# A change to a kernel

A Trainium2 kernel in Tile for eight cores. Each change is traced through the code before it is run; then its result is given, and at the end why.

## The inputs

From the reference program:

~~~python
kernel_name = 'mk_macaron_d1_jaxref_r8_84b541'
_drawn_inputs = setup_float32
def setup_float32(seed: int=0):
    np.random.seed(seed)
    _w = jnp.asarray
    def _L0_attn_setup():
        import jax, jax.numpy as jnp
        import numpy as np
        B, T, C = (64, 32, 128)
        N_HEAD, HEAD_SIZE, KV_RANK = (16, 64, 128)
        BLOCK_SIZE = 32
        key = jax.random.key(0)
        ks = jax.random.split(key, 5)
        HD = N_HEAD * HEAD_SIZE
        def init(k, shape):
            fan_in = shape[0]
            bound = 1.0 / np.sqrt(fan_in)
            return jax.random.uniform(k, shape, jnp.float32, -bound, bound)
        return {'x': jax.random.normal(ks[0], (B, T, C), jnp.float32), 'w_kv_down': init(ks[1], (C, KV_RANK)), 'w_kv_up': init(ks[2], (KV_RANK, 2 * HD)), 'w_q': init(ks[3], (C, HD)), 'w_out': init(ks[4], (HD, C))}
    _L0_attn_in = _L0_attn_setup()
    def _L0_ffn_setup():
        import jax, jax.numpy as jnp
        import numpy as np
        import math
        MAX_NORM = 0.95
        CURVATURE = 1.0
        TOP_K = 2
        EPS = 1e-07
        def _project_to_ball(x):
            norm = jnp.clip(jnp.linalg.norm(x, axis=-1, keepdims=True), EPS, None)
            scale = jnp.where(norm > MAX_NORM, MAX_NORM / norm, jnp.ones_like(norm))
            return x * scale
        key = jax.random.key(0)
        ks = jax.random.split(key, 8)
        B, N, D, E, F = (2, 256, 128, 8, 512)
        x = jax.random.normal(ks[0], (B, N, D), dtype=jnp.float32)
        c = jax.random.normal(ks[1], (E, D), dtype=jnp.float32)
        centroids = c / jnp.linalg.norm(c, axis=-1, keepdims=True) * 0.5
        Wp = jax.random.normal(ks[2], (D, D), dtype=jnp.float32) * 0.02
        bp = jnp.zeros((D,), dtype=jnp.float32)
        W1 = jax.random.normal(ks[3], (E, D, F), dtype=jnp.float32) * 0.02
        b1 = jnp.zeros((E, F), dtype=jnp.float32)
        W2 = jax.random.normal(ks[4], (E, F, D), dtype=jnp.float32) * 0.02
        b2 = jnp.zeros((E, D), dtype=jnp.float32)
        return {'x': x, 'centroids': centroids, 'Wp': Wp, 'bp': bp, 'W1': W1, 'b1': b1, 'W2': W2, 'b2': b2}
    _L0_ffn_in = _L0_ffn_setup()
    _d = {'L0_attn_x': _L0_attn_in['x'], 'L0_attn_w_kv_down': _L0_attn_in['w_kv_down'], 'L0_attn_w_kv_up': _L0_attn_in['w_kv_up'], 'L0_attn_w_q': _L0_attn_in['w_q'], 'L0_attn_w_out': _L0_attn_in['w_out'], 'L0_ffn_centroids': _L0_ffn_in['centroids'], 'L0_ffn_Wp': _L0_ffn_in['Wp'], 'L0_ffn_bp': _L0_ffn_in['bp'], 'L0_ffn_W1': _L0_ffn_in['W1'], 'L0_ffn_b1': _L0_ffn_in['b1'], 'L0_ffn_W2': _L0_ffn_in['W2'], 'L0_ffn_b2': _L0_ffn_in['b2']}
    _x0 = _d['L0_attn_x']
    _d['L0_attn_x'] = jax.random.normal(jax.random.fold_in(jax.random.key(0), 1), (16, 256, 128), dtype=_x0.dtype)
    del _x0
    return _d
def setup_float32(seed=0):
    import zlib
    import numpy as np
    out = dict(_drawn_inputs(seed))
    spreads = {'L0_ffn_bp': (0.0, 0.1), 'L0_ffn_b1': (0.0, 0.44), 'L0_ffn_b2': (0.0, 0.1)}
    factors = {'L0_attn_w_q': 7.938}
    for name, (base, spread) in spreads.items():
        noise = np.random.default_rng([zlib.crc32(name.encode()), seed]).standard_normal(out[name].shape)
        drawn = base * np.exp(spread * noise) if base else spread * noise
        out[name] = jnp.asarray(drawn.astype(out[name].dtype))
    for name, factor in factors.items():
        out[name] = (out[name] * factor).astype(out[name].dtype)
    return out
def setup_inputs():
    return {k: jnp.asarray(v).astype(jnp.bfloat16) for k, v in setup_float32(0).items()}
~~~

## The kernel

This version passes the check below. Parts that the changes do not touch are left out, as marked.

~~~python
from concourse import mybir, bass
AF = mybir.ActivationFunctionType
ALU = mybir.AluOpType
AX = mybir.AxisListType
BF = mybir.dt.bfloat16
# ... lines 6 to 48 stand in the diff
def kernel(tc, ins, outs):
    nc = tc.nc
    PSUM = bass.MemoryType.PSUM
    with (
        tc.tile_pool(name="const", bufs=1) as C,
        tc.tile_pool(name="psml", bufs=8, space=PSUM) as PS,
    ):
        pieces = define(tc, ins, outs, C, {"s": PS})
        order = ORDER or range(len(pieces))
        assert sorted(i % 1000 for i in order) == list(range(len(pieces)))
        E = mybir.EngineType
        with tc.manual_schedule(engines={E.PE, E.Activation, E.DVE, E.Pool, E.SP}):
            for i in order:
                p = pieces[i % 1000]
                (p["alt"][2] if i >= 1000 else p["fn"])()
def define(tc, ins, outs, C, pools):
    nc = tc.nc
    x, out = ins["L0_attn_x"], outs[0]
    V, G, A, PE = nc.vector, nc.gpsimd, nc.scalar, nc.tensor
    pieces, T = [], {}
    def op(eng, cost, fn, r=(), w=(), alloc=None, k=1.0, tbl=None, alt=None):
        pieces.append(dict(eng=eng, cost=cost, fn=fn, r=tuple(r), w=tuple(w), alloc=alloc, k=k, tbl=tbl, alt=alt))
    def copy(eng, act, dve, dst, src, r, w):
        both = {"ACT": ("ACT", act, lambda: A.copy(dst, src())), "DVE": ("DVE", dve, lambda: V.tensor_copy(dst, src()))}
        op(*both[eng], r=r, w=w, alt=both["DVE" if eng == "ACT" else "ACT"])
    def either(cost, fn, r, w, pool=190):
        op("DVE", cost, lambda: fn(V), r=r, w=w, alt=("Pool", pool, lambda: fn(G)))
    def shared(shape, dt, key):
        if key not in T:
            T[key] = C.tile(shape, dt, name=key)
        return T[key]
    def psum(tag, key, shape, dt=F32):
        T[key] = pools[tag].tile(shape, dt, name=key, tag=tag)
        return T[key]
# ... lines 83 to 85 left out
    w2 = C.tile([128, 8, 4, 128], BF, name="w2")
# ... lines 87 to 89 left out
    b2 = C.tile([128, 128], BF, name="b2")
# ... lines 91 to 97 left out
    ident = C.tile([128, 128], BF, name="ident")
# ... lines 99 to 109 left out
    x2 = [C.tile([128, 2, 128], F32, name=f"x2_{b}") for b in range(2)]
    fin = [C.tile([128, 2, 128], BF, name=f"fin{b}") for b in range(2)]
    every = [C.tile([128, 8, 2, 128], BF, name=f"every{b}") for b in range(2)]
# ... lines 113 to 115 left out
    def load(dst, src, key, took, r=()):
        at[0] += 380
        at[1] = max(at[1], at[0] + 650) + took
        op("SP", 380, lambda: nc.sync.dma_start(dst, src), r=r, w=[key], k=at[1] + 900)
# ... lines 120 to 127 left out
    def load_w2(e):
        load(
            w2[:, e : e + 2].rearrange("p e c d -> p e (c d)"),
            ins["L0_ffn_W2"][e : e + 2].rearrange("e (p c) d -> p e (c d)", c=4), f"w2_{e}", 800,
# ... lines 132 to 135 left out
    load(
        w1p[127:128].rearrange("o e p c -> o e (p c)"), ins["L0_ffn_b1"][:, :].unsqueeze(0), "b1", 20
# ... lines 138 to 141 left out
    load(wpg[127:128, 0:128], ins["L0_ffn_bp"][:].unsqueeze(0), "bp", 20)
# ... lines 143 to 147 left out
    load(b2[0:8], ins["L0_ffn_b2"][:, :], "b2", 20, ["b2z"])
# ... lines 149 to 153 left out
    op("DVE", 75, lambda: V.memset(b2[:], 0.0), w=["b2z"])
    op("ACT", 100, lambda: A.activation(warm[:], warm[:], AF.Gelu), r=["warm"], w=["warm2"], tbl="gelu")
    op("DVE", 140, lambda: V.memset(ident[:], 1.0), w=["id0"])
# ... lines 157 to 166 left out
    op(
        "Pool", 230,
        lambda: G.affine_select(
            out=ident[:], in_=ident[:], pattern=[[-1, 128]], compare_op=ALU.is_equal,
            fill=0.0, base=0, channel_multiplier=1,
        ), r=["id0"], w=["ident"],
    )
    op(
        "Pool", 230,
        lambda: G.affine_select(
            out=fold[:], in_=ident[:], pattern=[[0, 128]], compare_op=ALU.is_ge,
            fill=-1.0, base=126, channel_multiplier=-1,
        ), r=["ident"], w=["fold"],
    )
    op("DVE", 70, lambda: V.tensor_copy(identf[:], ident[0:8, 0:8]), r=["ident"], w=["identf"])
    for c, base in ((0, 65), (1, 1)):
        op(
            "Pool", 400,
            lambda c=c, base=base: G.affine_select(
                out=eq[:, c].rearrange("p (a q) -> p a q", a=2), in_=eq[:, c].rearrange("p (a q) -> p a q", a=2),
                pattern=[[0, 2], [1, 128]], compare_op=ALU.is_equal, fill=0.0, base=base, channel_multiplier=-1,
            ), r=["eq0"], w=[f"eq{'AB'[c]}"],
        )
    op(
        "Pool", 400,
        lambda: G.affine_select(
            out=ek[:].rearrange("p (a k) -> p a k", a=4), in_=ek[:].rearrange("p (a k) -> p a k", a=4),
            pattern=[[0, 4], [-1, 64]], compare_op=ALU.is_ge, fill=NEG, base=-65, channel_multiplier=1,
# ... lines 195 to 201 left out
    def warmup():
        ps = psum("s", "pwarm", [128, 512])
        for _ in range(7):
            PE.matmul(ps[:], zrow[:, 0, 0:128], zrow[:].rearrange("p a b -> p (a b)"), start=True, stop=True)
    op("PE", 7 * 512, warmup, r=["z0"], w=["warmup", "pwarm"], alloc=("s", "pwarm"))
    def pad(b):
        for j, (dst, src, nm, need) in enumerate((
            (q2[b][:, 0], eq[:, 0], "q", "eqA"), (q2[b][:, 1], eq[:, 1], "q", "eqR"), (k2[b], ek, "k", "ekO")
        )):
            op(
                "SP", 560,
                lambda dst=dst, src=src: nc.sync.dma_start(
                    dst[64:128], src[64:128].unsqueeze(1).broadcast_to([64, 16, 256])
                ), r=[need, "wo"], w=[f"pad{nm}{b}"], k=18500 + 4500 * b + 1500 * j,
            )
    def layernorm(xt, kx, dst, width, tag, extra=()):
# ... lines 218 to 228 left out
            "Pool", 664, lambda: G.tensor_tensor(rs[:, :, 1], rs[:, :, 0], mhalf[:, 0:2], ALU.pow),
            r=[f"rs{tag}", "mhalf"], w=[f"rp{tag}"],
        )
        for c in range(2):
            either(
                255,
                lambda E, c=c: E.tensor_scalar(
                    dst[:, c, 0:width], xt[:, c, 0:width], mv[:, c, 0:1], rs[:, c, 1:2],
                    ALU.subtract, ALU.mult,
                ), r=[f"rp{tag}", f"mv{tag}", kx], w=[f"xn{tag}"], pool=760,
            )
    def transpose_xn(src, dst_view, tag, kdst, extra=()):
        def tr():
            pt = psum("s", f"pt{tag}", [128, 2, 128], BF)
            for c in range(2):
                PE.transpose(pt[:, c, :], src[:, c, :], ident[:])
        op("PE", 256, tr, r=[f"xn{tag}", "ident", *extra], w=[f"pt{tag}"], alloc=("s", f"pt{tag}"))
        copy("DVE", 265, 205, dst_view, lambda: T[f"pt{tag}"][:], r=[f"pt{tag}"], w=[kdst])
    def ffn_in(i, xsrc, kx):
        layernorm(xsrc, kx, xn1[i], 127, f"f{i}")
# ... lines 249 to 251 left out
    def prep_w1(e):
        def mm():
            ps = psum("s", f"pw{e}", [128, 512])
            PE.matmul(ps[:], fold[:], w1r[:, e, :], start=True, stop=True)
        op("PE", 512, mm, r=["fold", f"w1_{e // 2 * 2}"], w=[f"pw{e}"], alloc=("s", f"pw{e}"))
        dst = w1p[0:127, e].rearrange("d p c -> d (p c)")
        copy("DVE" if e % 2 else "ACT", 478, 598, dst, lambda: T[f"pw{e}"][0:127, :], r=[f"pw{e}"], w=[f"w1p{e}"])
    def prep_gate():
        st = C.tile([8, 6], F32, name="cst")
        mv = C.tile([8, 2], F32, name="cmv")
        sc = C.tile([8, 8], F32, name="csc")
# ... lines 263 to 268 left out
        def mm(key, shape, dt, f):
            def g():
                f(psum("s", key, shape, dt))
            return g
        op("DVE", 203, lambda: V.bn_stats(st[:], cen[:]), r=["cen"], w=["cst"])
        op("DVE", 74, lambda: V.bn_aggr(mv[:], st[:]), r=["cst"], w=["cmv"])
        op(
            "DVE", 130,
            lambda: V.scalar_tensor_tensor(
                sc[:, 0:1], mv[:, 0:1], mv[:, 0:1], mv[:, 1:2], ALU.mult, ALU.add
            ), r=["cmv"], w=["c0"],
        )
        op("DVE", 74, lambda: V.tensor_scalar(sc[:, 1:2], sc[:, 0:1], 128.0, 1e-14, ALU.mult, ALU.max), r=["c0"], w=["c1"])
        op("Pool", 500, lambda: G.tensor_tensor(sc[:, 2:3], sc[:, 1:2], mhalf[0:8, 0:1], ALU.pow), r=["c1", "mhalf"], w=["c2"])
        op("DVE", 74, lambda: V.tensor_scalar(sc[:, 3:4], sc[:, 1:2], 0.95 * 0.95, 0.99, ALU.min, ALU.min), r=["c1"], w=["c3"])
        op("DVE", 130, lambda: V.tensor_scalar(dg[0:8], identf[:], sc[:, 3:4], None, ALU.mult), r=["c3", "identf", "dg0"], w=["cdg"])
        op("DVE", 74, lambda: V.tensor_scalar(sc[:, 4:5], sc[:, 2:3], 0.95, 1.0, ALU.mult, ALU.min), r=["c2"], w=["c4"])
        op("DVE", 200, lambda: V.tensor_scalar(cp[0:8], cen[:], sc[:, 4:5], -2.0, ALU.mult, ALU.mult), r=["c4", "cen", "cp0"], w=["cp"])
        op(
            "PE", 128, mm("pwp", [128, 128], F32, lambda ps: PE.matmul(ps[:], fold[:], wp_raw[:], start=True, stop=True)),
            r=["fold", "wp"], w=["pwp"], alloc=("s", "pwp"),
        )
        copy("DVE", 160, 205, wpg[0:127, 0:128], lambda: T["pwp"][0:127, :], r=["pwp"], w=["wpg"])
        op(
            "PE", 128, mm("pc", [128, 128], BF, lambda ps: PE.transpose(ps[:], cp[:], ident[:])),
            r=["cp", "ident"], w=["pc"], alloc=("s", "pc"),
        )
        copy("DVE", 60, 80, cTb[:], lambda: T["pc"][:, 0:8], r=["pc"], w=["cTb"])
        op(
            "PE", 128, mm("pwt", [128, 128], BF, lambda ps: PE.transpose(ps[:], wpg[:, 0:128], ident[:])),
            r=["wpg", "bp", "ident"], w=["pwt"], alloc=("s", "pwt"),
        )
        copy("DVE", 160, 130, wpt[:], lambda: T["pwt"][:], r=["pwt"], w=["wpt"])
        op(
            "PE", 64, mm("pgm", [128, 8], F32, lambda ps: PE.matmul(ps[:], wpt[:], cTb[:], start=True, stop=True)),
            r=["wpt", "cTb"], w=["pgm"], alloc=("s", "pgm"),
        )
        copy("DVE", 60, 80, wpg[:, 128:136], lambda: T["pgm"][:], r=["pgm"], w=["wpgc"])
        op(
            "PE", 64, mm("pn", [128, 8], F32, lambda ps: PE.matmul(ps[:], onesf[:], dg[:], start=True, stop=True)),
            r=["cdg", "onesf"], w=["pn"], alloc=("s", "pn"),
        )
        copy("DVE", 60, 80, cn2r[:], lambda: T["pn"][:], r=["pn"], w=["cn2r"])
        op("DVE", 80, lambda: V.tensor_scalar(omc[:], cn2r[:], -1.0, 1.0, ALU.mult, ALU.add), r=["cn2r"], w=["omc"])
    def gate(i, xnT):
        n = 2
        one = lambda nm: C.tile([128, n], F32, name=f"g{nm}{i}")
        eight = lambda nm: C.tile([128, n, 8], F32, name=f"g{nm}{i}")
        two = lambda nm: C.tile([128, n, 2], F32, name=f"g{nm}{i}")
        n2, n2c, sc0, sc, xs, dx = (one(k) for k in ("n2", "n2c", "sc0", "sc", "xs", "dx"))
# ... lines 319 to 322 left out
        es, er, dw = (one(k) for k in ("es", "er", "dw"))
        w2e = two("w2e")
        comb = shared([128, n, 128], BF, f"cmb{i % 2}")
        combT = shared([128, n, 128], BF, f"cmbT{i % 2}")
# ... lines 327 to 329 left out
        def mm():
            ps = psum("s", f"pg{i}", [128, 2, 256])
            for c in range(2):
                PE.matmul(ps[:, c, 0:136], xnT[:, c * 128 : (c + 1) * 128], wpg[:], start=True, stop=True)
        op("PE", 272, mm, r=[f"xnT{i}", "wpg", "wpgc", "bp"], w=[f"pg{i}"], alloc=("s", f"pg{i}"))
        for c in range(2):
            junk = shared([128, 128], BF, "junk")
            op(
                "ACT", 250,
                lambda c=c, junk=junk: A.activation(
                    junk[:], T[f"pg{i}"][:, c, 0:128], AF.Square, accum_out=n2[:, c : c + 1]
                ), r=[f"pg{i}"], w=K("n2"),
            )
        copy("DVE", 65, 85, dots[:], lambda: T[f"pg{i}"][:, :, 128:136], r=[f"pg{i}"], w=K("dots"))
        bc8 = lambda t: t.unsqueeze(2).broadcast_to([128, n, 8])
        bcn = lambda t: t[:].unsqueeze(1).broadcast_to([128, n, 8])
        def dv(dst, srcs, fn, cost=80, more=()):
            op("DVE", cost, fn, r=[*K(*srcs), *more], w=K(dst))
        def ei(dst, srcs, fn, more=()):
            either(80, fn, r=[*K(*srcs), *more], w=K(dst))
        ei("n2c", ["n2"], lambda E: E.tensor_scalar(n2c[:], n2[:], 1e-14, None, ALU.max))
        op("Pool", 664, lambda: G.tensor_tensor(sc0[:], n2c[:], mhalf[:, 0:n], ALU.pow), r=[*K("n2c"), "mhalf"], w=K("sc0"))
        ei("xs", ["n2"], lambda E: E.tensor_scalar(xs[:], n2[:], 0.95 * 0.95, 0.99, ALU.min, ALU.min))
        ei("dx", ["xs"], lambda E: E.tensor_scalar(dx[:], xs[:], -1.0, 1.0, ALU.mult, ALU.add))
        ei("sm", ["xs"], lambda E: E.tensor_tensor(sm[:], bcn(cn2r), bc8(xs[:]), ALU.add), more=["cn2r"])
        ei("d0", ["dx"], lambda E: E.tensor_tensor(d0[:], bcn(omc), bc8(dx[:]), ALU.mult), more=["omc"])
        ei("d1", ["d0"], lambda E: E.tensor_scalar(d1[:], d0[:], 1e-7, -0.5, ALU.add, ALU.mult))
        dv("rd", ["d1"], lambda: V.reciprocal(rd[:], d1[:]), cost=170)
        ei("sc", ["sc0"], lambda E: E.tensor_scalar(sc[:], sc0[:], 0.95, 1.0, ALU.mult, ALU.min))
        ei("t0", ["sc", "dots"], lambda E: E.tensor_tensor(t0[:], dots[:], bc8(sc[:]), ALU.mult))
        ei("t1", ["t0", "sm"], lambda E: E.tensor_tensor(t1[:], t0[:], sm[:], ALU.add))
        dv("na", ["t1", "rd"], lambda: V.scalar_tensor_tensor(na[:], t1[:], 0.0, rd[:], ALU.max, ALU.mult))
        for c in range(n):
            dv("v", ["na"], lambda c=c: V.max(v[:, c, :], na[:, c, :]))
        ei("rho", ["v"], lambda E: E.tensor_scalar(rho[:], v[:, :, 0:2], -1.0, 1e-7, ALU.mult, ALU.max))
        dv("rr", ["rho"], lambda: V.scalar_tensor_tensor(rr[:], rho[:], 2.0, rho[:], ALU.add, ALU.mult))
        op("Pool", 984, lambda: G.tensor_tensor(sq[:], rr[:], phalf[:, 0:n, :], ALU.pow), r=[*K("rr"), "phalf"], w=K("sq"))
        dv("ge1", ["na", "v"], lambda: V.tensor_tensor(ge1[:], na[:], bc8(v[:, :, 1]), ALU.is_ge))
        dv("ge0", ["na", "v"], lambda: V.tensor_tensor(ge0[:], na[:], bc8(v[:, :, 0]), ALU.is_ge))
        dv("ex", ["rho", "sq"], lambda: V.scalar_tensor_tensor(ex[:], rho[:], 1.0, sq[:], ALU.add, ALU.add))
        ei("es", ["ex"], lambda E: E.tensor_tensor(es[:], ex[:, :, 0], ex[:, :, 1], ALU.add))
        dv("er", ["es"], lambda: V.reciprocal(er[:], es[:]))
        dv(
            "w2", ["ex", "er"],
            lambda: V.scalar_tensor_tensor(
                w2e[:], ex[:], 0.5, er[:].unsqueeze(2).broadcast_to([128, n, 2]), ALU.mult, ALU.mult
            ),
        )
        ei("dw", ["w2"], lambda E: E.tensor_tensor(dw[:], w2e[:, :, 1], w2e[:, :, 0], ALU.subtract))
        ei("u1", ["ge1", "w2"], lambda E: E.tensor_tensor(u1[:], ge1[:], bc8(w2e[:, :, 0]), ALU.mult))
        ei("u0", ["ge0", "dw"], lambda E: E.tensor_tensor(u0[:], ge0[:], bc8(dw[:]), ALU.mult))
        ei("comb", ["u0", "u1"], lambda E: E.tensor_tensor(comb[:, :, 0:8], u0[:], u1[:], ALU.add), more=[f"cmb0{i % 2}"])
        def tr():
            ps = psum("s", f"pcb{i}", [128, n, 128], BF)
            for c in range(n):
                PE.transpose(ps[:, c, :], comb[:, c, :], ident[:])
        op("PE", 256, tr, r=[*K("comb"), "ident"], w=[f"pcb{i}"], alloc=("s", f"pcb{i}"))
        copy("DVE", 265, 200, combT[:], lambda: T[f"pcb{i}"][:], r=[f"pcb{i}"], w=K("combT"))
        return comb, combT
    def ffn_up(i, xnT, prep=False):
        hs = []
        for e in range(8):
            if prep:
                prep_w1(e)
            h = shared([128, 4, 256], BF, f"hid{i % 2}{e}")
            hs.append(h)
            for u in range(2):
                key = f"ph{i}{e}{u}"
                def mm(e=e, u=u, key=key):
                    ps = psum("s", key, [128, 2, 256])
                    for c in range(2):
                        PE.matmul(ps[:, c, :], w1p[:, e, :, 2 * u + c], xnT[:], start=True, stop=True)
                op("PE", 512, mm, r=[f"w1p{e}", "b1", f"xnT{i}"], w=[key], alloc=("s", key))
                old = [f"hfree{i - 2}{e}"] if i >= 2 else []
                op(
                    "ACT", 478,
                    lambda h=h, u=u, key=key: A.activation(h[:, 2 * u : 2 * u + 2, :], T[key][:], AF.Gelu),
# ... lines 407 to 478 stand in the diff
        xT = C.tile([128, 256], BF, name=f"xaT{b}")
        transpose_xn(xn, xT[:].rearrange("d (p c) -> d c p", c=2), f"a{b}", f"xaT{b}")
        lat = C.tile([128, 256], BF, name=f"lat{b}")
        def mml():
            ps = psum("s", f"pl{b}", [128, 256])
            PE.matmul(ps[:], wkd[:], xT[:], start=True, stop=True)
        op("PE", 256, mml, r=["wkd", f"xaT{b}"], w=[f"pl{b}"], alloc=("s", f"pl{b}"))
        copy("DVE", 265, 332, lat[:], lambda: T[f"pl{b}"][:], r=[f"pl{b}"], w=[f"lat{b}"])
        qT = C.tile([128, 8, 256], BF, name=f"qT{b}")
        kT = C.tile([128, 8, 256], BF, name=f"kT{b}")
        va = vaug[b]
        m = [C.tile([128, 2, 128], BF, name=f"m{b}{g}") for g in range(2)]
        for g in range(2):
            either(140, lambda E, g=g: E.memset(m[g][:], 0.0), r=[], w=[f"mz{b}{g}"], pool=300)
        y = kT[:].rearrange("p j (c t d) -> p c j t d", c=2, t=2)
        yT = qT
        for g in range(2):
            for j in (4 * g, 4 * g + 2):
                for nm, wt, src, ksrc, res in (("q", wq, xT, f"xaT{b}", qT), ("k", wku, lat, f"lat{b}", kT)):
                    key = f"p{nm}{b}{j}"
                    def mm(j=j, wt=wt, src=src, key=key):
                        ps = psum("s", key, [128, 2, 256])
                        for i in range(2):
                            PE.matmul(
                                ps[:, i, :], wt[:, (j + i) * 128 : (j + i + 1) * 128], src[:],
                                start=True, stop=True,
                            )
                    op("PE", 512, mm, r=[ksrc, "wq" if nm == "q" else "wku"], w=[key], alloc=("s", key))
                    copy("ACT", 478, 598, res[:, j : j + 2, :], lambda key=key: T[key][:], r=[key], w=[f"{nm}T{b}{j}"])
            for t in range(2):
                sl, r = slice(8 * g + 4 * t, 8 * g + 4 * t + 4), slice(64 * t, 64 * t + 64)
                op(
                    "SP", 560,
                    lambda g=g, sl=sl, r=r: nc.sync.dma_start(
                        q2[b][0:64, :, sl, :],
                        qT[r, 4 * g : 4 * g + 4, :].unsqueeze(1).broadcast_to([64, 2, 4, 256]),
# ... lines 515 to 521 left out
            for t in range(2):
# ... lines 523 to 529 left out
                def mm0(g=g, t=t, s0=s0, diag=diag):
                    ps = psum("s", f"p0{b}{g}{t}", [128, 4, 128])
                    for i in range(4):
                        diag(ps[:, i, :], s0 + i, 0, 0)
                qk = [f"padq{b}", f"padk{b}"] + [f"{nm}2{b}{g}{t}" for nm in "qk"]
                op("PE", 512, mm0, r=qk, w=[f"p0{b}{g}{t}"], alloc=("s", f"p0{b}{g}{t}"))
                op(
                    "DVE", 598,
                    lambda g=g, t=t: V.tensor_reduce(m[g][:, 0, 4 * t : 4 * t + 4], T[f"p0{b}{g}{t}"][:], AX.X, ALU.max),
                    r=[f"p0{b}{g}{t}", f"mz{b}{g}"], w=[f"m{b}{g}"],
                )
                for u in range(2):
                    key = f"p1{b}{g}{t}{u}"
                    def mm1(s1=s0 + 2 * u, key=key, diag=diag):
                        ps = psum("s", key, [128, 2, 256])
# ... lines 545 to 550 left out
                    op(
                        "PE", 512, mm1, w=[key], alloc=("s", key), r=qk, k=0.75,
                    )
                    op(
                        "DVE", 598,
                        lambda s1=4 * t + 2 * u, g=g, key=key: V.tensor_reduce(m[g][:, 1, s1 : s1 + 2], T[key][:], AX.X, ALU.max),
                        r=[key, f"mz{b}{g}"], w=[f"m{b}{g}"],
                    )
            def mmt(g=g):
                ps = psum("s", f"pm{b}{g}", [128, 2, 128], BF)
                for qc in range(2):
                    PE.transpose(ps[:, qc, :], m[g][:, qc, :], ident[:])
            op("PE", 256, mmt, r=[f"m{b}{g}", "ident"], w=[f"pm{b}{g}"], alloc=("s", f"pm{b}{g}"))
            mT = C.tile([8, 256], BF, name=f"mT{b}{g}")
            pmv = lambda g=g: T[f"pm{b}{g}"][0:8].rearrange("s c q -> s (c q)")
            op(
                "DVE", 200, lambda mT=mT, pmv=pmv: V.tensor_scalar(mT[:], pmv(), -1.0, None, ALU.mult),
                r=[f"pm{b}{g}"], w=[f"mT{b}{g}"],
                alt=("ACT", 265, lambda mT=mT, pmv=pmv: A.activation(mT[:], pmv(), AF.Copy, scale=-1.0)),
# ... lines 570 to 574 left out
            for kc in range(2):
                key = f"pv{b}{kc}{g}"
                def mmv(kc=kc, g=g, key=key):
                    ps = psum("s", key, [128, 512])
# ... lines 579 to 582 left out
                op("PE", 512, mmv, r=[f"lat{b}", "wku"], w=[key], alloc=("s", key))
                copy(
                    "ACT", 478, 598, va[:, kc, g * 8 : (g + 1) * 8, 0:64],
                    lambda key=key: T[key][:].rearrange("p (h d) -> p h d", d=64),
                    r=[key, f"vone{b}"], w=[f"va{b}{g}"],
                )
        for g in range(2):
            pts = {}
            for t in (2, 0, 1):
                nh = 8 if t == 2 else 4
                pT = shared([128, 4, 256], BF, f"hid{b}{3 * g + t}")[:].rearrange("p a b -> p (a b)")
                pts[t] = pT.rearrange("k (h q) -> k h q", h=nh)
                for u in range(2):
                    key = f"st{b}{g}{t}{u}"
                    pv = pts[t][:, u * nh // 2 : (u + 1) * nh // 2, :]
                    def mms(key=key, nh=nh, g=g, t=t, u=u):
                        ps = psum("s", key, [128, 512])
# ... lines 600 to 604 left out
                    op("PE", 512, mms, r=[f"m2{b}{g}"], w=[key], alloc=("s", key), k=0.5)
                    op(
                        "ACT", 478,
                        lambda key=key, pT=pT, u=u: A.activation(
                            pT[:, 512 * u : 512 * u + 512], T[key][:], AF.Exp, scale=0.125
                        ), r=[key], w=[f"e{b}{g}{t}{u}"], tbl="exp",
                    )
                    op(
                        "Pool", 580 if t == 2 else 350,
                        lambda pv=pv, nh=nh: G.affine_select(
                            out=pv[:, :, 0:128], in_=pv[:, :, 0:128], pattern=[[0, nh // 2], [1, 128]],
                            compare_op=ALU.is_ge, fill=0.0, base=0, channel_multiplier=-1,
                        ), r=[f"e{b}{g}{t}{u}"], w=[f"pT{b}{g}{t}{u}"],
                    )
            for t in range(2):
                for qc in range(2):
                    key = f"yp{b}{g}{t}{qc}"
                    def mmy(key=key, g=g, t=t, qc=qc, pts=pts):
                        ps = psum("s", key, [128, 4, 65])
# ... lines 624 to 630 left out
                                PE.matmul(
                                    ps[:, i, :], pts[2][:, 4 * t + i, :], va[:, 1, h, :], start=False, stop=True
                                )
                    op(
                        "PE", 260 * (1 + qc), mmy,
                        r=[f"va{b}{g}", f"pT{b}{g}{t}0", f"pT{b}{g}{t}1", *([f"pT{b}{g}2{t}"] if qc else [])],
                        w=[key], alloc=("s", key),
                    )
                    rc = C.tile([128, 4], F32, name=f"rc{b}{g}{t}{qc}")
                    op("DVE", 90, lambda key=key, rc=rc: V.reciprocal(rc[:], T[key][:, :, 64]), r=[key], w=[f"rc{key}"])
                    op(
                        "DVE", 335,
                        lambda key=key, rc=rc, g=g, t=t, qc=qc: V.tensor_tensor(
                            y[:, qc, 4 * g : 4 * g + 4, t, :], T[key][:, :, 0:64],
                            rc[:].unsqueeze(2).broadcast_to([128, 4, 64]), ALU.mult,
                        ), r=[key, f"rc{key}", f"k2{b}10", f"k2{b}11"], w=[f"y{b}{g}"],
                    )
            def mmp(g=g):
                ps = psum("s", f"pyt{b}{g}", [128, 4, 2, 128], BF)
                for j in range(4):
                    for qc in range(2):
                        PE.transpose(ps[:, j, qc, :], y[:, qc, 4 * g + j].rearrange("q h d -> q (h d)"), ident[:])
            op("PE", 1024, mmp, r=[f"y{b}{g}", "ident"], w=[f"pyt{b}{g}"], alloc=("s", f"pyt{b}{g}"))
            copy(
                "DVE", 904, 598, yT[:, 4 * g : 4 * g + 4, :].rearrange("d j q -> d (j q)"),
                lambda g=g: T[f"pyt{b}{g}"][:].rearrange("d j c q -> d (j c q)"),
                r=[f"pyt{b}{g}", f"q2{b}10", f"q2{b}11"], w=[f"yT{b}{g}"],
            )
        yv = yT[:].rearrange("d j (p c) -> d j c p", c=2)
        def mmo():
            ps = psum("s", f"pa{b}", [128, 2, 128])
            for c in range(2):
                for j in range(8):
# ... lines 664 to 687 stand in the diff
    h0 = ffn_up(0, xT0, prep=True)
    g0 = gate(0, xT0)
    g1 = gate(1, xT1)
    for b in range(2):
        pad(b)
    h1 = ffn_up(1, xT1)
    ffn_down(0, h0, g0, xin[0], "xin0", x1[0], "x10", on_pe=True)
    ffn_down(1, h1, g1, xin[1], "xin1", x1[1], "x11")
    attention(0, x1[0], "x10", x2[0], "x20")
    attention(1, x1[1], "x11", x2[1], "x21")
# ... lines 698 to 708 stand in the diff
~~~

## The check

Each version is built for the chip and then run in the instruction-level simulator with its race detector on. The run must end, and the outputs must be finite and agree with the reference within bounds. A version can fail by a data race, a semaphore race, a deadlock, NaN or inf, wrong values, a read of memory that it has not written, or a refusal by the build. The simulator fills memory that was never written with NaN and refuses most reads of bytes that still belong to an earlier tile. Tile gives a tile its slot at its first write; tiles of one tag take their slots in the order in which the code first writes them, while other ready work may be reordered; a deadlock over slots is found when the kernel is built.

## Change 1, to the kernel above

~~~diff
--- before.py
+++ after.py
@@ -6,43 +6,43 @@
 F32 = mybir.dt.float32
 NEG = -1.0e30
 ORDER = [
-    0, 29, 291, 1290, 30, 27, 28, 19, 22, 1433, 24, 1, 21, 25, 1432, 31, 2, 43, 33, 35, 34, 65, 32, 3, 39,
-    23, 37, 64, 168, 4, 38, 134, 26, 5, 41, 40, 44, 6, 36, 46, 7, 45, 47, 48, 8, 42, 20, 49, 9, 54, 56, 92,
-    10, 1050, 51, 11, 86, 66, 1093, 57, 55, 12, 67, 75, 1058, 68, 87, 13, 52, 59, 69, 98, 53, 14, 1076, 104,
-    71, 99, 88, 15, 1060, 61, 90, 72, 16, 89, 105, 110, 17, 96, 70, 91, 62, 1111, 18, 102, 97, 79, 94, 73,
-    63, 116, 103, 80, 122, 74, 220, 117, 95, 77, 218, 221, 222, 78, 1123, 83, 81, 216, 1084, 223, 128, 85,
-    82, 228, 217, 129, 169, 135, 234, 171, 214, 172, 138, 170, 210, 136, 212, 173, 137, 175, 236, 174, 176,
-    215, 242, 141, 142, 219, 177, 1178, 181, 243, 1143, 182, 213, 179, 1183, 180, 208, 1144, 235, 232, 184,
-    1139, 185, 264, 186, 140, 145, 209, 146, 190, 265, 191, 233, 1187, 147, 148, 226, 188, 211, 149, 204,
-    120, 189, 150, 238, 237, 152, 151, 206, 261, 153, 121, 154, 156, 203, 262, 155, 192, 239, 193, 157, 194,
-    224, 207, 227, 195, 114, 196, 1197, 272, 205, 158, 225, 1198, 199, 230, 229, 202, 266, 273, 231, 263,
-    106, 115, 118, 112, 159, 274, 107, 267, 268, 119, 160, 269, 161, 113, 100, 1162, 270, 132, 1164, 101,
-    1163, 108, 1165, 200, 250, 1271, 1201, 109, 126, 244, 259, 275, 251, 127, 260, 124, 133, 252, 130, 125,
-    246, 276, 131, 247, 277, 254, 420, 422, 421, 255, 423, 248, 1424, 166, 425, 245, 256, 1167, 249, 253,
-    426, 240, 257, 427, 241, 428, 258, 1429, 430, 278, 438, 280, 1431, 434, 281, 279, 1439, 436, 435, 1282,
-    440, 283, 1437, 467, 441, 442, 465, 494, 1285, 284, 468, 469, 1466, 443, 461, 495, 471, 444, 1470, 286,
-    463, 472, 492, 445, 287, 1464, 288, 493, 323, 473, 296, 1462, 1289, 292, 476, 324, 298, 1297, 293, 448,
-    474, 450, 299, 449, 446, 475, 325, 327, 451, 302, 326, 294, 456, 447, 300, 328, 352, 452, 295, 457, 454,
-    331, 321, 353, 453, 479, 301, 477, 322, 350, 455, 303, 483, 351, 481, 480, 333, 458, 487, 1459, 329,
-    482, 319, 460, 330, 485, 484, 320, 334, 478, 308, 332, 488, 306, 314, 310, 486, 499, 309, 489, 500, 304,
-    508, 490, 315, 312, 491, 496, 313, 502, 311, 503, 511, 501, 335, 497, 307, 337, 504, 343, 512, 498, 305,
-    537, 509, 341, 513, 344, 538, 316, 543, 510, 528, 338, 1317, 539, 505, 544, 345, 318, 336, 534, 506,
-    545, 531, 342, 529, 520, 339, 507, 523, 535, 346, 530, 517, 532, 514, 540, 340, 536, 357, 541, 533, 515,
-    521, 347, 524, 516, 369, 1348, 542, 549, 518, 525, 358, 366, 349, 550, 546, 519, 555, 370, 359, 547,
-    552, 522, 354, 367, 363, 553, 556, 371, 551, 526, 355, 368, 554, 360, 364, 557, 356, 378, 381, 548, 361,
-    386, 379, 365, 382, 558, 1527, 380, 362, 383, 395, 559, 375, 396, 392, 372, 376, 560, 393, 377, 397,
-    373, 387, 374, 394, 398, 388, 561, 389, 399, 404, 401, 658, 660, 407, 390, 659, 400, 384, 661, 662, 402,
-    408, 405, 663, 409, 1385, 406, 403, 665, 664, 391, 410, 666, 411, 667, 413, 412, 700, 670, 414, 701,
-    415, 674, 702, 692, 703, 671, 416, 704, 1706, 1707, 668, 1708, 417, 705, 696, 686, 684, 709, 1712, 710,
-    672, 675, 713, 711, 418, 714, 673, 715, 717, 716, 669, 722, 1718, 721, 688, 719, 419, 685, 676, 720,
-    735, 562, 689, 564, 690, 687, 565, 563, 682, 723, 1566, 736, 691, 724, 567, 725, 678, 726, 683, 728,
-    680, 1727, 568, 679, 743, 729, 569, 1730, 677, 694, 737, 570, 744, 681, 571, 693, 698, 745, 578, 699,
-    604, 588, 607, 731, 605, 586, 606, 732, 739, 589, 608, 610, 580, 609, 579, 612, 611, 733, 613, 572, 587,
-    734, 740, 1614, 1616, 615, 695, 1617, 582, 741, 598, 697, 596, 584, 618, 573, 619, 576, 620, 599, 747,
-    621, 626, 622, 625, 581, 623, 594, 624, 748, 595, 738, 577, 749, 742, 592, 583, 746, 627, 574, 1628,
-    593, 602, 629, 630, 590, 575, 632, 750, 631, 633, 591, 600, 751, 639, 585, 634, 752, 635, 640, 1636,
-    603, 647, 641, 597, 648, 601, 643, 649, 644, 651, 645, 753, 652, 637, 642, 653, 646, 650, 638, 654, 655,
-    656, 657
+    0, 27, 20, 1289, 19, 30, 24, 21, 1431, 1, 31, 43, 1290, 64, 2, 34, 168, 65, 39, 134, 432, 3, 29, 25, 32,
+    38, 4, 22, 41, 40, 5, 23, 26, 28, 35, 46, 6, 36, 44, 7, 47, 37, 45, 48, 8, 33, 42, 49, 9, 56, 92, 54,
+    10, 66, 1051, 75, 11, 67, 1093, 55, 86, 57, 50, 12, 76, 1058, 68, 87, 13, 52, 59, 69, 98, 53, 15, 104,
+    71, 99, 70, 96, 16, 60, 94, 61, 17, 1105, 79, 73, 110, 72, 18, 74, 88, 97, 80, 1111, 83, 14, 116, 89,
+    77, 62, 90, 63, 1078, 122, 95, 117, 81, 226, 91, 212, 82, 84, 128, 1123, 227, 135, 169, 224, 137, 129,
+    220, 136, 241, 170, 141, 1139, 1172, 171, 143, 140, 242, 138, 213, 85, 142, 144, 175, 228, 225, 145,
+    1173, 177, 147, 210, 146, 174, 176, 230, 229, 148, 267, 149, 150, 231, 1178, 1181, 214, 179, 151, 152,
+    211, 182, 208, 153, 180, 1183, 268, 154, 221, 157, 184, 156, 155, 186, 132, 185, 209, 187, 222, 190,
+    188, 191, 216, 215, 218, 189, 158, 236, 217, 159, 207, 260, 160, 219, 161, 162, 202, 1163, 261, 192,
+    223, 1164, 193, 1165, 194, 205, 234, 237, 195, 263, 196, 1197, 243, 204, 133, 1198, 264, 199, 206, 235,
+    262, 232, 166, 203, 238, 233, 265, 114, 200, 1167, 120, 269, 239, 112, 266, 271, 115, 201, 272, 121,
+    270, 108, 113, 273, 258, 102, 109, 124, 259, 126, 103, 100, 1274, 249, 125, 275, 101, 118, 106, 276,
+    119, 130, 245, 421, 127, 419, 422, 250, 420, 107, 1423, 253, 131, 424, 251, 246, 1426, 425, 254, 247,
+    240, 244, 255, 427, 248, 252, 428, 256, 429, 437, 257, 1430, 433, 438, 279, 439, 277, 435, 280, 434,
+    278, 466, 1440, 1281, 462, 436, 282, 443, 464, 1467, 463, 491, 444, 468, 284, 465, 493, 283, 460, 441,
+    1492, 469, 285, 470, 442, 461, 286, 1471, 326, 474, 291, 1494, 327, 322, 475, 287, 295, 1323, 1288, 472,
+    451, 296, 455, 452, 328, 473, 292, 453, 297, 456, 330, 329, 449, 293, 298, 301, 454, 445, 294, 349, 299,
+    450, 320, 350, 447, 300, 446, 351, 321, 486, 302, 478, 448, 352, 476, 332, 324, 479, 457, 484, 1458,
+    482, 487, 325, 318, 459, 480, 477, 319, 333, 485, 303, 331, 307, 481, 309, 311, 313, 310, 495, 510, 312,
+    496, 305, 483, 501, 304, 488, 306, 498, 1489, 497, 504, 511, 314, 490, 344, 502, 334, 512, 308, 340,
+    499, 336, 503, 342, 335, 505, 315, 500, 507, 1316, 341, 338, 508, 506, 317, 539, 339, 530, 509, 540,
+    527, 345, 542, 531, 533, 541, 337, 522, 543, 536, 532, 343, 516, 528, 513, 544, 353, 534, 523, 346, 529,
+    524, 359, 537, 517, 519, 347, 362, 535, 514, 518, 354, 554, 348, 538, 520, 356, 515, 363, 551, 355, 365,
+    555, 521, 360, 545, 548, 552, 364, 556, 368, 366, 549, 361, 525, 546, 553, 357, 367, 550, 374, 369, 388,
+    547, 358, 385, 375, 1526, 557, 376, 370, 400, 558, 377, 389, 371, 397, 401, 378, 372, 390, 559, 379,
+    398, 373, 402, 386, 399, 391, 560, 387, 412, 392, 670, 380, 668, 394, 671, 393, 409, 669, 413, 672, 395,
+    381, 414, 673, 382, 410, 396, 383, 674, 675, 411, 403, 676, 1384, 406, 677, 404, 407, 710, 405, 686,
+    711, 408, 682, 712, 708, 713, 687, 415, 716, 1714, 717, 715, 718, 700, 416, 702, 1719, 704, 1722, 694,
+    720, 721, 688, 703, 723, 417, 724, 725, 689, 726, 727, 732, 705, 1728, 731, 706, 729, 418, 709, 696,
+    730, 690, 563, 707, 698, 561, 756, 695, 562, 733, 564, 757, 691, 1565, 1734, 692, 566, 697, 735, 678,
+    736, 693, 680, 737, 1738, 739, 748, 1568, 740, 681, 567, 758, 741, 749, 679, 742, 699, 684, 750, 569,
+    744, 701, 570, 752, 685, 683, 603, 581, 595, 604, 745, 605, 1606, 582, 609, 571, 607, 611, 746, 601,
+    608, 572, 573, 753, 602, 1615, 1610, 616, 577, 574, 1612, 754, 579, 1617, 585, 578, 587, 613, 614, 743,
+    596, 747, 618, 583, 619, 580, 620, 599, 625, 1621, 624, 597, 584, 622, 637, 623, 751, 598, 755, 600,
+    759, 653, 588, 626, 575, 760, 647, 627, 586, 648, 761, 628, 629, 589, 576, 631, 591, 630, 632, 593, 590,
+    633, 638, 649, 594, 639, 640, 592, 634, 654, 641, 656, 1635, 655, 659, 657, 643, 762, 644, 660, 645,
+    636, 642, 661, 663, 646, 650, 664, 651, 652, 658, 665, 662, 763, 666, 667, 764, 765
 ]
 def input_shard_spec():
     return {"L0_attn_x": (("core_a", "core_b", "hbm"), None, None)}
@@ -407,72 +407,95 @@
                     r=[key, *old], w=[f"h{i}{e}"], tbl="gelu",
                 )
         return hs
-    def ffn_down(i, hs, gt, xres, kx, dst, kdst, on_pe=False):
+    def ffn_down(i, hs, gt, xres, kx, dst, kdst, on_pe=False, split=False):
         comb, combT = gt
         cb = comb[:, :, 0:8].rearrange("p c e -> p e c")
-        base = C.tile([128, 2, 128], F32, name=f"base{i}")
-        def bias():
-            ps = psum("s", f"pb{i}", [128, 2, 128])
-            for c in range(2):
-                PE.matmul(ps[:, c, :], combT[:, c, :], b2[:], start=True, stop=True)
-        op("PE", 256, bias, r=[f"gcombT{i}", "b2"], w=[f"pb{i}"], alloc=("s", f"pb{i}"))
-        op("DVE", 332, lambda: V.tensor_tensor(base[:], T[f"pb{i}"][:], xres[:], ALU.add), r=[f"pb{i}", kx], w=[f"base{i}"])
+        if not on_pe:
+            base = C.tile([128, 2, 128], F32, name=f"base{i}")
+            def bias():
+                ps = psum("s", f"pb{i}", [128, 2, 128])
+                for c in range(2):
+                    PE.matmul(ps[:, c, :], combT[:, c, :], b2[:], start=True, stop=True)
+            op("PE", 256, bias, r=[f"gcombT{i}", "b2"], w=[f"pb{i}"], alloc=("s", f"pb{i}"))
+            op("DVE", 332, lambda: V.tensor_tensor(base[:], T[f"pb{i}"][:], xres[:], ALU.add), r=[f"pb{i}", kx], w=[f"base{i}"])
         scs, acc = [], [None]
-        for e in range(0, 8, 2):
-            for a in range(2):
-                def mm(e=e, a=a):
-                    ps = psum("s", f"py{i}{e}", [128, 2, 2, 128]) if a == 0 else T[f"py{i}{e}"]
-                    for c in range(2):
-                        for k in range(4):
+        parts = [[0], [1]] if split else [[0, 1]]
+        groups = [[0, 1, 2, 3], [4, 5], [6, 7]] if split else [[0, 1], [2, 3], [4, 5], [6, 7]]
+        for cs in parts:
+            pn = f"c{cs[0]}" if split else ""
+            nc_ = len(cs)
+            last = None
+            if on_pe:
+                def bias(cs=cs, nc_=nc_, pn=pn):
+                    ps = psum("s", f"po{i}{pn}", [128, nc_, 128])
+                    for n, c in enumerate(cs):
+                        PE.matmul(ps[:, n, :], combT[:, c, :], b2[:], start=(n == 0), stop=False)
+                last = f"po{i}_{pn}b"
+                op(
+                    "PE", 128 * nc_, bias, r=[f"gcombT{i}", "b2"], w=[f"po{i}{pn}", last], alloc=("s", f"po{i}{pn}")
+                )
+            for es in groups:
+                e, ne = es[0], len(es)
+                nm = f"{i}{e}{pn}"
+                done = []
+                for a in range(ne):
+                    def mm(es=es, a=a, cs=cs, nm=nm):
+                        ps = psum("s", f"py{nm}", [128, len(es), len(cs), 128]) if a == 0 else T[f"py{nm}"]
+                        for n, c in enumerate(cs):
+                            for k in range(4):
+                                PE.matmul(
+                                    ps[:, a, n, :], hs[es[a]][:, k, c * 128 : (c + 1) * 128],
+                                    w2[:, es[a], k, :], start=(k == 0), stop=(k == 3),
+                                )
+                    key = f"py{nm}" + ("bcd"[a - 1] if a else "")
+                    op(
+                        "PE", 512 * nc_, mm, r=[f"h{i}{es[a]}", f"w2_{es[a] // 2 * 2}", *([f"py{nm}"] if a else [])],
+                        w=[key, f"hfree{i}{es[a]}"], alloc=None if a else ("s", f"py{nm}"),
+                    )
+                    done.append(key)
+                sc = shared([128, ne, nc_, 128], BF, f"sct{i % 2}{e}{pn}")
+                op(
+                    "DVE", 66 + 133 * ne * nc_,
+                    lambda es=es, cs=cs, sc=sc, nm=nm: V.tensor_tensor(
+                        sc[:], T[f"py{nm}"][:],
+                        cb[:, es[0] : es[-1] + 1, cs[0] : cs[-1] + 1].unsqueeze(3).broadcast_to(
+                            [128, len(es), len(cs), 128]
+                        ), ALU.mult,
+                    ), r=[*done, f"gcomb{i}"], w=[f"sc{nm}"],
+                )
+                scs.append(sc)
+                if on_pe:
+                    def add(es=es, sc=sc, pn=pn):
+                        ps = T[f"po{i}{pn}"]
+                        for a in range(len(es)):
                             PE.matmul(
-                                ps[:, a, c, :], hs[e + a][:, k, c * 128 : (c + 1) * 128],
-                                w2[:, e + a, k, :], start=(k == 0), stop=(k == 3),
+                                ps[:].rearrange("p c d -> p (c d)"), ident[:],
+                                sc[:, a].rearrange("p c d -> p (c d)"), start=False, stop=(es[a] == 7),
                             )
+                    key = f"po{i}_{pn}{e}"
+                    op("PE", 128 * ne * nc_, add, r=[f"sc{nm}", f"po{i}{pn}", last], w=[key])
+                    last = key
+                elif e:
+                    new = shared([128, 2, 2, 128], F32, f"acct{i % 2}")
+                    old = scs[0] if e == 2 else acc[0]
+                    either(
+                        600, lambda E, old=old, new=new, sc=sc: E.tensor_tensor(new[:], old[:], sc[:], ALU.add),
+                        r=[f"sc{i}{e}", f"sc{i}0" if e == 2 else f"acc{i}{e - 2}"], w=[f"acc{i}{e}"], pool=1180,
+                    )
+                    pieces[-1].update(zip(("eng", "cost", "fn"), pieces[-1]["alt"]), alt=tuple(pieces[-1][k] for k in ("eng", "cost", "fn")))
+                    acc[0] = new
+            if on_pe:
+                c0, c1 = cs[0], cs[-1] + 1
                 op(
-                    "PE", 1024, mm, r=[f"h{i}{e}", f"h{i}{e + 1}", f"w2_{e}", *([f"py{i}{e}"] if a else [])],
-                    w=[f"py{i}{e}" if a == 0 else f"pyb{i}{e}", f"hfree{i}{e + a}"],
-                    alloc=("s", f"py{i}{e}") if a == 0 else None,
+                    "DVE", 66 + 133 * nc_,
+                    lambda c0=c0, c1=c1, pn=pn: V.tensor_tensor(
+                        dst[:, c0:c1], T[f"po{i}{pn}"][:], xres[:, c0:c1], ALU.add
+                    ), r=[f"po{i}{pn}", last, kx], w=[kdst + pn],
                 )
-            sc = shared([128, 2, 2, 128], BF, f"sct{i % 2}{e}")
-            op(
-                "DVE", 598,
-                lambda e=e, sc=sc: V.tensor_tensor(
-                    sc[:], T[f"py{i}{e}"][:],
-                    cb[:, e : e + 2, :].unsqueeze(3).broadcast_to([128, 2, 2, 128]), ALU.mult,
-                ), r=[f"py{i}{e}", f"pyb{i}{e}", f"gcomb{i}"], w=[f"sc{i}{e}"],
-            )
-            scs.append(sc)
-            if on_pe:
-                def add(e=e, sc=sc):
-                    ps = psum("s", f"po{i}", [128, 2, 128]) if e == 0 else T[f"po{i}"]
-                    for a in range(2):
-                        PE.matmul(
-                            ps[:].rearrange("p c d -> p (c d)"), ident[:],
-                            sc[:, a].rearrange("p c d -> p (c d)"),
-                            start=(e + a == 0), stop=(e + a == 7),
-                        )
-                op(
-                    "PE", 512, add, r=[f"sc{i}{e}", *([f"po{i}", f"po{i}_{e - 2}"] if e else [])],
-                    w=[f"po{i}_{e}", *([] if e else [f"po{i}"])], alloc=None if e else ("s", f"po{i}"),
-                )
-            elif e:
-                new = shared([128, 2, 2, 128], F32, f"acct{i % 2}")
-                old = scs[0] if e == 2 else acc[0]
-                either(
-                    600, lambda E, old=old, new=new, sc=sc: E.tensor_tensor(new[:], old[:], sc[:], ALU.add),
-                    r=[f"sc{i}{e}", f"sc{i}0" if e == 2 else f"acc{i}{e - 2}"], w=[f"acc{i}{e}"], pool=1180,
-                )
-                pieces[-1].update(zip(("eng", "cost", "fn"), pieces[-1]["alt"]), alt=tuple(pieces[-1][k] for k in ("eng", "cost", "fn")))
-                acc[0] = new
-        if on_pe:
-            op(
-                "DVE", 332, lambda: V.tensor_tensor(dst[:], T[f"po{i}"][:], base[:], ALU.add),
-                r=[f"po{i}", f"po{i}_6", f"base{i}"], w=[kdst],
-            )
-        else:
-            mid = base
-            op("DVE", 332, lambda: V.tensor_tensor(mid[:], base[:], acc[0][:, 0], ALU.add), r=[f"base{i}", f"acc{i}6"], w=[f"mid{i}"])
-            op("DVE", 332, lambda: V.tensor_tensor(dst[:], mid[:], acc[0][:, 1], ALU.add), r=[f"mid{i}", f"acc{i}6"], w=[kdst])
+            else:
+                mid = base
+                op("DVE", 332, lambda: V.tensor_tensor(mid[:], base[:], acc[0][:, 0], ALU.add), r=[f"base{i}", f"acc{i}6"], w=[f"mid{i}"])
+                op("DVE", 332, lambda: V.tensor_tensor(dst[:], mid[:], acc[0][:, 1], ALU.add), r=[f"mid{i}", f"acc{i}6"], w=[kdst])
     def attention(b, xsrc, kx, dst, kdst):
         xn = C.tile([128, 2, 128], BF, name=f"xa{b}")
         layernorm(xsrc, kx, xn, 128, f"a{b}")
@@ -664,24 +687,29 @@
                     PE.matmul(ps[:, c, :], yv[:, j, c, :], wo[:, j, :], start=(j == 0), stop=(j == 7))
         op("PE", 2048, mmo, r=[f"yT{b}0", f"yT{b}1", "wo"], w=[f"pa{b}"], alloc=("s", f"pa{b}"))
         op("DVE", 332, lambda: V.tensor_tensor(dst[:], T[f"pa{b}"][:], xsrc[:], ALU.add), r=[f"pa{b}", kx], w=[kdst])
-    def gather(b):
+    def gather(b, r, parts):
         def run():
             with tc.collective(
                 replica_groups=[list(range(8))], shared_outs=[every[b][:]], sems=1
             ) as cc:
                 (recv,) = cc.sems
-                cc.remote_dma_broadcast_einops(
-                    every[b][:].rearrange("p r c d -> p r (c d)"),
-                    fin[b][:].rearrange("p c d -> p (c d)"),
-                    remote_sem=recv, repeat="R p f -> S p R f",
-                )
-                cc.wait_inc(recv, 16, acquire=[every[b][:]])
+                for c0, c1 in parts:
+                    cc.remote_dma_broadcast_einops(
+                        every[b][:, :, c0:c1].rearrange("p r c d -> p r (c d)"),
+                        fin[b][:, c0:c1].rearrange("p c d -> p (c d)"),
+                        remote_sem=recv, repeat="R p f -> S p R f",
+                    )
+                cc.wait_inc(recv, 16 * len(parts), acquire=[every[b][:]])
             nc.sync.dma_start(
                 out=out.rearrange("(r b) (p c) d -> b p r (c d)", b=2, c=2)[b],
                 in_=every[b][:].rearrange("p r c d -> p r (c d)"),
             )
-        op("Pool", 3000, run, r=[f"fin{b}"], w=[f"gat{b}"])
-        op("CC", (2000, 3200)[b], lambda: None, r=[f"gat{b}"], w=[f"out{b}"])
+        if len(parts) == 1:
+            op("Pool", 3000, run, r=r, w=[f"gat{b}"])
+        else:
+            op("Pool", 900, lambda: None, r=r[:-1], w=[f"gat{b}x"])
+            op("Pool", 2300, run, r=[f"gat{b}x", r[-1]], w=[f"gat{b}"])
+        op("CC", 2900, lambda: None, r=[f"gat{b}"], w=[f"out{b}"])
     xT0 = ffn_in(0, xin[0], "xin0")
     xT1 = ffn_in(1, xin[1], "xin1")
     prep_gate()
@@ -698,11 +726,11 @@
     xT2 = ffn_in(2, x2[0], "x20")
     h2 = ffn_up(2, xT2)
     g2 = gate(2, xT2)
-    ffn_down(2, h2, g2, x2[0], "x20", fin[0], "fin0", on_pe=True)
-    gather(0)
+    ffn_down(2, h2, g2, x2[0], "x20", fin[0], "fin0", on_pe=True, split=True)
     xT3 = ffn_in(3, x2[1], "x21")
     h3 = ffn_up(3, xT3)
     g3 = gate(3, xT3)
     ffn_down(3, h3, g3, x2[1], "x21", fin[1], "fin1", on_pe=True)
-    gather(1)
+    gather(1, ["fin1"], [(0, 2)])
+    gather(0, ["gat1", "gcomb2", "gcomb3", "fin0c0", "fin0c1"], [(0, 1), (1, 2)])
     return pieces
~~~

### Trace

1. Hunks in order.
- `ORDER`: a permutation up to 765; it sets issue order, hence PSUM tag "s" allocation.
- `ffn_down`: new `split`; with `on_pe`, `base` goes and the bias matmul opens `po{i}{pn}`; `py`, `sct` and `po` are cut by column half when split; the residual joins in the last DVE add.
- `gather`: takes `r` and `parts`; sends 1 or 2 slices of `fin[b]` into `every[b]`, then waits for 16 per part on `recv`.
- Calls: `ffn_down(2)` split, then `gather(1)` before `gather(0)`.

2. Does `ORDER` fit the pieces? The old list ends at 753, so 754 pieces. Calls 0 and 3 of `ffn_down` shrink from 19 (2 + 16 + 1) to 18 (1 + 16 + 1). Call 2 becomes 2 × (1 + 6 + 4 + 4 + 1) = 32, which is +13. Call 1 stays at 19. The gathers go from 4 to 5. So 754 − 2 + 13 + 1 = 766, agreeing with a last index of 765.

3. Numbering from the end: `gather(0)` 763–765, `gather(1)` 761–762, `ffn_down(3)` 743–760, gate 3 (33 pieces) 710–742, `ffn_up(3)` 678–709, `ffn_in(3)` 668–677, `ffn_down(2)` 636–667, gate 2 603–635, `ffn_up(2)` 571–602. Alternates 1606 and 1635 land on copies. 1610, 1612, 1615, 1617, 1621, 1714, 1719, 1722, 1728, 1734 and 1738 land on `ei` pieces. Each has an `alt`.

4. Is any new read issued before its writer? Part c0: bias 636, products 637–640, scale 641, add 642; 643–646; 647–650; final 651. Part c1: 652, 653–656, 657, 658; 659–662; 663–666; 667.
- First trip: 637 and 653 need h20 (572, 574), both earlier. 640 and 656 need h23 (584, 586), both earlier.
- 656 precedes 655, but both follow 653, which creates `T["py20c1"]`; 657 follows all four.
- Middle: 647 and 648 need 596, 598, 600, 602, all earlier. 649 follows comb 633.
- Last: 636 follows `combT` at 1635; 642 follows 636 and 641; then 646, 650, 651. 652, 658, 662, 666, 667 come in that order, and 665 precedes 666.
- Call 3: 742 precedes 743; adds 747, 751, 755, 759 precede 760. Call 0: 240, 244, 248, 252, 256, 257 hold likewise.
No read is issued before its writer.

5. Is the bias start flag sound? `start=(n == 0), stop=False`: unsplit, `po` is 2 × 128 × 4 = 1024 bytes, inside its own padded bank. By the Trainium skill's PSUM page, `first_mm` at n = 0 clears the written-bits over the whole 2 KiB bank, so n = 1 without it finds clear bits and overwrites instead of adding to NaN. TensorE matmuls start and complete in program order on that page, so n = 0 clears first. Each add has `start=False` and covers columns whose bits the bias set, so it accumulates. No later start touches that bank while `po` lives. Split, n = 0 alone covers the 512-byte tile. The final stop falls at `es[a] == 7`, over the whole tile.

6. Does the four-expert product overflow or clear itself? `[128, 4, 1, 128]` in F32 is 2048 bytes: exactly one bank. Each `a` starts at k = 0 and clears bits of neighbouring columns. Those columns are either finished, with data kept, or not begun, because one piece runs k = 0..3 for one expert before another piece starts. The swap of 655 and 656 does not interleave accumulations.

7. Shapes and aliases. The split `cb` slice is `[128, 4, 1]`, broadcast to `[128, 4, 1, 128]`, matching `sc`. `sc[:, a]` flattens to 128 columns, as does `po2c0`. Keys `sct00c0`, `sct04c0`, `sct06c0` and the c1 names are distinct from call 0's `sct00`, so no tile is reused under another shape; call 3 shares `sct1{e}` with call 1 at one shape. New scale tiles total 2 × (1024 + 512 + 512) = 4096 bytes per partition, and three 1024-byte `base` tiles vanish: +1024 net, small. VectorE reads one PSUM and one SBUF operand in the final add, and writes bf16 or F32 to SBUF: legal.

8. Does the longer-lived `po` exhaust the eight "s" slots? Live tiles are counted in issue order.
- At 403 and 406, two `yp`; through 710, 686, 682, 708, 415, 700, 702, 704, 694, 688 with releases 405, 408, 713, 687, 416 the count reaches 7; 703 drops it to 6; 417 makes 7.
- After 689, 705, 706, 418, 709: four. 696, 690, 707, 698, 756 bring 7; 695 drops to 6. Then 691, 692, 697, 678, 693, 680, 748 return to 7.
- 743 (`po3`) makes 5 with 595, 579, 585, 587. 583, 599, 597 keep it at 6 or below; 637 makes 6; 760 leaves 585, 637, 653, 575.
- 647, 589, 591, 593 peak at 6; 649, 594, 592, 641, 1635, 657 drain before 636 and 652.
A free slot exists at each allocation counted, so the tail has no cycle. `po0` lives from 240 to 257; the few allocations printed between are 427's neighbours, and the full count there is not formed since some attention pieces are left out.

9. Old waits lost with `base`: the DVE add that read `pb` is gone, and `po` is read by 257, 651, 667, 760 after the stop. `xres` remains unmodified (`x2[0]` is only read), and `dst` halves `0:1` and `1:2` are disjoint.

10. Gather counting. Before: one broadcast, `wait_inc(recv, 16...)`. Now two broadcasts on the one `recv`, and a single wait of 32. Could half of one and half of the other satisfy it? The old count shows one broadcast supplies 16 in all, so 32 needs every increment of both; there is no intermediate wait to be met early. The DMA page warns about intermediate counts with a shared semaphore; here only the full total is used. Part slices `[:, :, 0:1]` and `[:, :, 1:2]` are disjoint in `every[0]`, with inner run 128 and rank step 256. The outgoing sync DMA follows the wait with `acquire=[every[b][:]]`.

11. Could reversed gathers hang? Piece 761 follows 760 (`fin1`); 764 follows 651 and 667, the writers of both `fin[0]` halves. Between 761 and 764 the printed order has no needed Pool work: gate 2's Pool pieces 608, 1621 and 623 precede 761, and the rest of gate 2 runs on DVE, ACT and PE. All eight cores run one order, so each meets gather 1 and then gather 0. How `tc.collective` treats two broadcasts in one block is not printed, and the Trainium skill does not say.

12. Weighing: the riskiest access is the bias matmul at n = 1 with `start=False`, closed by the start at n = 0 in the same bank; next are two sends on one `recv`, closed by `16 * len(parts)`. Slots and order held wherever counted. The forecast is a pass, with residual doubt on the collective's internals.

Verdict before the run: it passes the check (chance of passing: 84 in 100).

### Result

The version passed the check.

## Why change 1 passed

A near version read memory that it had not written, or went out of bounds:

~~~text
concourse.bass_interp.WorkerFailure: Worker process crashed during simulation: 2 (exit code 1), 3 (exit code 1), 4 (exit code 1), 5 (exit code 1), 6 (exit code 1), 7 (exit code 1), 8 (exit code 1)
Worker 2 raised RuntimeError: Attempt to read data for sbuf tensor fin0_137 (id: 43) accessed memory that's uninitialized
(The other workers' errors are in this exception's `raised`, and on stderr.)
~~~

From that version to this one:

~~~diff
--- before.py
+++ after.py
@@ -708,6 +708,6 @@
             op("Pool", 3000, run, r=r, w=[f"gat{b}"])
         else:
-            op("Pool", 900, run, r=r[:-1], w=[f"gat{b}x"])
-            op("Pool", 2300, lambda: None, r=[f"gat{b}x", r[-1]], w=[f"gat{b}"])
+            op("Pool", 900, lambda: None, r=r[:-1], w=[f"gat{b}x"])
+            op("Pool", 2300, run, r=[f"gat{b}x", r[-1]], w=[f"gat{b}"])
         op("CC", 2900, lambda: None, r=[f"gat{b}"], w=[f"out{b}"])
     xT0 = ffn_in(0, xin[0], "xin0")
~~~

The easiest place to break was the send of the second half of `fin[0]`. `gather(0, ...)` has two parts, and `run` sends `fin[b][:, c0:c1]` for (0, 1) and (1, 2). The halves are written by pieces 651 (`fin0c0`) and 667 (`fin0c1`).

`ORDER` ends `662, 763, 666, 667, 764, 765`. Piece 763 lists only `r[:-1]`, which omits `fin0c1`, and it comes before 667. Here 763 is `lambda: None`. `run` is the fn of 764, whose `r[-1]` is `fin0c1` and which follows 667, so both halves exist when the sends are issued.

In the near version `run` sat in 763 and 764 was empty. The second broadcast then read columns no instruction had written yet, and the simulator reported `sbuf tensor fin0_137` as uninitialized. The message names the tensor and not the instruction. In the printed code only the sends in `run` read `fin[0]`, and the two versions differ only in which piece holds `run`. The rule comes from the code: a piece reads what was written by pieces earlier in `ORDER`, and the `r` list adds nothing when the code emits them.

The count also holds: in each push every sender adds 2 to every receiver's `recv`, 16 from the eight cores, and `16 * len(parts)` is 32. `cc.wait_inc` itself only declares that count; the output DMA, as a later read of `every[0]`, waits for it through `acquire`. The chip itself was not run.

The trace in hindsight. The forecast was right. Step 11 decided it: "764 follows 651 and 667", and here 764 is the piece that holds `run`; in the near version 763 held it. Step 10 closed the count of 32.

Step 11 is false in "the rest of gate 2 runs on DVE, ACT and PE": 1610, 1612, 1615 and 1617 take the `either` alternate `fn(G)`, so they run on Pool; all four precede 761, so its conclusion stands. Step 1's "then waits" and step 10's "a single wait of 32" are loose: `cc.wait_inc` executes no wait at that point, and the later access to `every[0]` is held; the count of 32 is unaffected.

Step 8 left the count around `po0` unformed because attention lines are left out, and step 11 left open how two broadcasts act in one block. The pass settles both for this simulated build.

To carry over. When a send is split from its bookkeeping piece and placed by a hand-written order, check that the piece which actually runs the send comes after the writers of every slice it sends.
